# Layer 1 attention: PSUM transposes moved to a three-bank ring shared with the output turn, with ScalarE and VectorE row steps reordered

A Trainium2 kernel in raw Bass, reviewed for correctness before it was run.

## The reference

~~~python
import numpy as np
import jax
import jax.numpy as jnp
def _softmax(x, axis=-1):
    return jax.nn.softmax(x, axis=axis)
def _gelu(x):
    return jax.nn.gelu(x, approximate=True)
def _silu(x):
    return jax.nn.silu(x)
def _sigmoid(x):
    return jax.nn.sigmoid(x)
def _layernorm(x, axis=-1, eps=1e-5):
    m = jnp.mean(x, axis=axis, keepdims=True)
    v = jnp.var(x, axis=axis, keepdims=True)
    return (x - m) / jnp.sqrt(v + eps)
def _scatter_add(tgt, idx, src, axis=0):
    return tgt.at[idx].add(src)
def _segment_sum(src, seg, n):
    return jax.ops.segment_sum(src, seg, n)
kernel_name = 'mk_conv_preact_d2_conv_nchw192_122339'
def setup_inputs(seed: int = 0):
    np.random.seed(seed)
    _w = jnp.asarray
    def _rec_inputs():
        import jax
        import jax.numpy as jnp
        _gk = jax.random.key(seed)
        x = -0.001003 + 1 * jax.random.normal(jax.random.fold_in(_gk, 1), (2, 192, 64, 64), jnp.float32)
        return x
    x = _rec_inputs()
    def _L0_conv_setup():
        import jax, jax.numpy as jnp
        import numpy as np
        from jax import lax
        DIM = 192
        HEADS = 4
        EPS = 1e-12
        def _l2norm(t, axis):
            n = jnp.sqrt(jnp.sum(t * t, axis=axis, keepdims=True))
            return t / jnp.maximum(n, EPS)
        key = jax.random.key(seed)
        ks = jax.random.split(key, 8)
        b, c, h, w = (2, DIM, 64, 64)
        x = jax.random.normal(ks[0], (b, c, h, w), dtype=jnp.float32)
        w_qkv = jax.random.normal(ks[1], (3 * c, c), dtype=jnp.float32) * 0.05
        b_qkv = jax.random.normal(ks[2], (3 * c,), dtype=jnp.float32) * 0.05
        w_dw = jax.random.normal(ks[3], (3 * c, 1, 3, 3), dtype=jnp.float32) * 0.05
        b_dw = jax.random.normal(ks[4], (3 * c,), dtype=jnp.float32) * 0.05
        w_proj = jax.random.normal(ks[5], (c, c), dtype=jnp.float32) * 0.05
        b_proj = jax.random.normal(ks[6], (c,), dtype=jnp.float32) * 0.05
        temperature = jnp.ones((HEADS, 1, 1), dtype=jnp.float32)
        return {'x': x, 'w_qkv': w_qkv, 'b_qkv': b_qkv, 'w_dw': w_dw, 'b_dw': b_dw, 'w_proj': w_proj, 'b_proj': b_proj, 'temperature': temperature}
    _L0_conv_all = _L0_conv_setup()
    _L0_conv_in = {k: v for k, v in _L0_conv_all.items() if k in ('w_qkv', 'b_qkv', 'w_dw', 'b_dw', 'w_proj', 'b_proj', 'temperature', )}
    del _L0_conv_all
    def _L1_conv_setup():
        import jax, jax.numpy as jnp
        import numpy as np
        B, C, H, W = (16, 192, 48, 48)
        EPS = 1e-05
        key = jax.random.key(seed)
        ks = jax.random.split(key, 5)
        dim = C
        x = jax.random.normal(ks[0], (B, C, H, W), dtype=jnp.float32)
        ln_w = jnp.ones((dim,), dtype=jnp.float32)
        ln_b = jnp.zeros((dim,), dtype=jnp.float32)
        s = 1.0 / np.sqrt(dim)
        Wq = jax.random.uniform(ks[1], (dim, dim), jnp.float32, -s, s)
        Wk = jax.random.uniform(ks[2], (dim, dim), jnp.float32, -s, s)
        Wv = jax.random.uniform(ks[3], (dim, dim), jnp.float32, -s, s)
        w1 = jnp.ones((1,), dtype=jnp.float32)
        w2 = jnp.ones((1,), dtype=jnp.float32)
        return {'x': x, 'ln_w': ln_w, 'ln_b': ln_b, 'Wq': Wq, 'Wk': Wk, 'Wv': Wv, 'w1': w1, 'w2': w2}
    _L1_conv_all = _L1_conv_setup()
    _L1_conv_in = {k: v for k, v in _L1_conv_all.items() if k in ('ln_w', 'ln_b', 'Wq', 'Wk', 'Wv', 'w1', 'w2', )}
    del _L1_conv_all
    return {
        "x": x,
        "L0_conv_w_qkv": _L0_conv_in["w_qkv"],
        "L0_conv_b_qkv": _L0_conv_in["b_qkv"],
        "L0_conv_w_dw": _L0_conv_in["w_dw"],
        "L0_conv_b_dw": _L0_conv_in["b_dw"],
        "L0_conv_w_proj": _L0_conv_in["w_proj"],
        "L0_conv_b_proj": _L0_conv_in["b_proj"],
        "L0_conv_temperature": _L0_conv_in["temperature"],
        "L1_conv_ln_w": _L1_conv_in["ln_w"],
        "L1_conv_ln_b": _L1_conv_in["ln_b"],
        "L1_conv_Wq": _L1_conv_in["Wq"],
        "L1_conv_Wk": _L1_conv_in["Wk"],
        "L1_conv_Wv": _L1_conv_in["Wv"],
        "L1_conv_w1": _L1_conv_in["w1"],
        "L1_conv_w2": _L1_conv_in["w2"],
    }
def reference(x, L0_conv_w_qkv, L0_conv_b_qkv, L0_conv_w_dw, L0_conv_b_dw, L0_conv_w_proj, L0_conv_b_proj, L0_conv_temperature, L1_conv_ln_w, L1_conv_ln_b, L1_conv_Wq, L1_conv_Wk, L1_conv_Wv, L1_conv_w1, L1_conv_w2):
    import jax
    import jax.numpy as jnp
    def _L0_conv_ref(x, w_qkv, b_qkv, w_dw, b_dw, w_proj, b_proj, temperature):
        import jax, jax.numpy as jnp
        import numpy as np
        from jax import lax
        DIM = 192
        HEADS = 4
        EPS = 1e-12
        def _l2norm(t, axis):
            n = jnp.sqrt(jnp.sum(t * t, axis=axis, keepdims=True))
            return t / jnp.maximum(n, EPS)
        b, c, h, w = x.shape
        heads = temperature.shape[0]
        hd = c // heads
        qkv = jnp.einsum('bchw,oc->bohw', x, w_qkv) + b_qkv[None, :, None, None]
        qkv = lax.conv_general_dilated(qkv, w_dw, window_strides=(1, 1), padding=((1, 1), (1, 1)), dimension_numbers=('NCHW', 'OIHW', 'NCHW'), feature_group_count=3 * c) + b_dw[None, :, None, None]
        q, k, v = jnp.split(qkv, 3, axis=1)
        q = q.reshape(b, heads, hd, h * w)
        k = k.reshape(b, heads, hd, h * w)
        v = v.reshape(b, heads, hd, h * w)
        q = _l2norm(q, axis=2)
        k = _l2norm(k, axis=2)
        attn = jnp.einsum('bhdn,bhdm->bhnm', q, k) * temperature[None]
        attn = jax.nn.softmax(attn, axis=-1)
        out = jnp.einsum('bhnm,bhdm->bhdn', attn, v)
        out = out.reshape(b, c, h, w)
        out = jnp.einsum('bchw,oc->bohw', out, w_proj) + b_proj[None, :, None, None]
        return out
    def _L1_conv_ref(x, ln_w, ln_b, Wq, Wk, Wv, w1, w2):
        import jax, jax.numpy as jnp
        import numpy as np
        B, C, H, W = (16, 192, 48, 48)
        EPS = 1e-05
        b, c, h, w = x.shape
        xf = x.reshape(b, c, h * w).transpose(0, 2, 1)
        mu = jnp.mean(xf, axis=-1, keepdims=True)
        var = jnp.mean(jnp.square(xf - mu), axis=-1, keepdims=True)
        xn = (xf - mu) * jax.lax.rsqrt(var + EPS) * ln_w + ln_b
        Q = jnp.einsum('bnc,dc->bnd', xn, Wq)
        K = jnp.einsum('bnc,dc->bnd', xn, Wk)
        V = jnp.einsum('bnc,dc->bnd', xn, Wv)
        S = jnp.einsum('bnd,bmd->bnm', Q, K)
        attn1 = jax.nn.softmax(S, axis=-1)
        attn2 = jnp.square(jax.nn.relu(S))
        e1, e2 = (jnp.exp(w1), jnp.exp(w2))
        denom = e1 + e2
        attn = e1 / denom * attn1 + e2 / denom * attn2
        out = jnp.einsum('bnm,bmd->bnd', attn, V)
        out = out.transpose(0, 2, 1).reshape(b, c, h, w)
        return out + x
    def _gn(v, G=32, eps=1e-5):
        B_, C_, H_, W_ = v.shape
        g = v.reshape(B_, G, C_ // G, H_, W_)
        m = jnp.mean(g, axis=(2, 3, 4), keepdims=True)
        s = jnp.var(g, axis=(2, 3, 4), keepdims=True)
        return ((g - m) / jnp.sqrt(s + eps)).reshape(v.shape)
    def _ln_c(v, eps=1e-6):
        m = jnp.mean(v, axis=1, keepdims=True)
        s = jnp.var(v, axis=1, keepdims=True)
        return (v - m) / jnp.sqrt(s + eps)
    def _ln_t(v, eps=1e-5):
        m = jnp.mean(v, axis=-1, keepdims=True)
        s = jnp.var(v, axis=-1, keepdims=True)
        return (v - m) / jnp.sqrt(s + eps)
    def _to_tokens(v):
        B_, C_, H_, W_ = v.shape
        return v.reshape(B_, C_, H_ * W_).transpose(0, 2, 1)
    def _from_tokens(t, like):
        B_, C_, H_, W_ = like.shape
        return t.transpose(0, 2, 1).reshape(B_, C_, H_, W_)
    x = x + _L0_conv_ref(_gn(x), L0_conv_w_qkv, L0_conv_b_qkv, L0_conv_w_dw, L0_conv_b_dw, L0_conv_w_proj, L0_conv_b_proj, L0_conv_temperature)
    x = x + _L1_conv_ref(_gn(x), L1_conv_ln_w, L1_conv_ln_b, L1_conv_Wq, L1_conv_Wk, L1_conv_Wv, L1_conv_w1, L1_conv_w2)
    return x
_drawn_inputs = setup_inputs
def setup_inputs(seed=0):
    import zlib
    import numpy as np
    out = dict(_drawn_inputs(seed))
    spreads = {'L0_conv_temperature': (1.0, 0.6), 'L1_conv_ln_w': (1.0, 0.2), 'L1_conv_ln_b': (0.0, 0.1)}
    factors = {'L0_conv_w_qkv': 8.0}
    for name, (base, spread) in spreads.items():
        noise = np.random.default_rng([zlib.crc32(name.encode()), seed]).standard_normal(out[name].shape)
        drawn = base * np.exp(spread * noise) if base else spread * noise
        out[name] = jnp.asarray(drawn.astype(out[name].dtype))
    for name, factor in factors.items():
        out[name] = (out[name] * factor).astype(out[name].dtype)
    return out
~~~

## The kernel before

This version passed the check below.

Parts that the change does not touch are left out, as marked.

~~~python
from contextlib import ExitStack
import concourse.bass as bass
from concourse import mybir
F32 = mybir.dt.float32
F16 = mybir.dt.float16
F32R = mybir.dt.float32r
ALU = mybir.AluOpType
ACT = mybir.ActivationFunctionType
AX_X = mybir.AxisListType.X
B, C, HH, WW = 2, 192, 64, 64
N = HH * WW
HEADS, HD = 4, 48
CT, CP = 2, 96
P = 128
HALF = 64
KR = HALF + HD
CH = 512
NCH = N // CH
KT = N // P
NB = 1024
NBL = N // NB
ROWS = CH // WW
TAPS = 9
PW = WW + 2
SPLIT = 4096.0
SAFE = 60.0
TILES_PAIR = 3
PAIRS = B * HEADS // 2
CONV_OPS = 2 * TAPS
USE_FIRST = 8 + 8 + 8 + 8
USE_EVEN = 8 + 8 + 8 + 4
USE_ODD = 8 + 8 + 8 + 8 + 4
USE_PAIR = USE_EVEN + USE_ODD
DEN_AT = {1: 12, 2: 4, 3: 4}
def group_norm_and_store(nc, x, consts, z_dram):
    with ExitStack() as ctx:
        def sb(name, shape, dt=F32):
            return ctx.enter_context(nc.sbuf_tensor(name, shape, dt))
        def sem(name):
            return ctx.enter_context(nc.semaphore(name))
        NT = B * CT
# ... lines 42 to 51 left out
        ps = ctx.enter_context(nc.psum_tensor("gn_ps", [P, 2, CH], F32))
# ... lines 53 to 121 left out
def layer0(nc, z_dram, w_qkv, vecs, temperature, consts, ss_dram, rn_dram, o_dram):
    with ExitStack() as ctx:
        def sb(name, shape, dt=F32):
            return ctx.enter_context(nc.sbuf_tensor(name, shape, dt))
        def psum(name, shape):
            return ctx.enter_context(nc.psum_tensor(name, shape, F32))
        def sem(name):
            return ctx.enter_context(nc.semaphore(name))
        ZS = 4
# ... lines 131 to 190 left out
        STEPS = NBL * KT
        NCONST = 4
        with nc.Block() as block:
# ... lines 194 to 338 left out
            def _(pe):
# ... lines 340 to 363 left out
                def denominators(g, j, use):
                    n, bank = use
                    helper_free(n)
                    pe.wait_ge(acc_free, NBL * g + j + 3)
                    pe.matmul(ps_h[:, bank, :], den_sel[:, :], acc_s[:, :], start=True, stop=True).then_inc(help_full, 1)
                uses = Uses(0)
                pe.wait_ge(const_in, 16 * NCONST)
# ... lines 371 to 414 left out
                def even(i):
# ... lines 416 to 424 left out
                    head(0, 2 * i, USE_FIRST + i * USE_PAIR, 0, prep)
                def odd(i, last):
                    def prep(j, m, uses):
                        if last:
# ... lines 429 to 450 left out
            def _(dve):
                def full(n):
                    dve.wait_ge(help_full, n + 1)
                def evac_project(slot, c, use):
# ... lines 455 to 457 left out
                    dve.tensor_scalar(pad[:, rows, 1:WW + 1], ps_h[0:KR, bank, :].rearrange("p (r c) -> p r c", c=WW),
                                      vec[0:KR, slot, 0:1], None, ALU.add).then_inc(help_free, 1)
                def conv(slot, dst, tiles, n_free):
                    dve.wait_ge(help_free, n_free)
# ... lines 462 to 479 left out
                def norms(k):
                    dve.wait_ge(ss_in, 16 * k + 16)
                    if not (isinstance(k, int) and k == 0):
                        dve.wait_ge(rn_out, 16 * k)
                    dve.tensor_scalar(nrm[:, :, :], nrm[:, :, :], 1e-24, None, ALU.max).then_inc(norm_asked, 1)
                    dve.wait_ge(norm_asked, k + 1)
                    dve.wait_ge(powed, k + 1)
# ... lines 487 to 491 left out
                    dve.scalar_tensor_tensor(out=nry[:, :, :], in0=nrt[:, :, :], scalar=1.5, in1=nry[:, :, :],
                                             op0=ALU.add, op1=ALU.mult).then_inc(norm_op, 1)
                    dve.wait_ge(norm_op, 4 * k + 3)
                    dve.tensor_scalar(nry[:, :, :], nry[:, :, :], SPLIT, None, ALU.mult).then_inc(norm_op, 1)
                def split(k):
                    dve.wait_ge(rn_in, 32 * k + 32)
# ... lines 498 to 536 left out
                dve.wait_ge(const_in, 16 * NCONST)
                dve.tensor_scalar(tabs[:, :], temp[:, :], -1.0, None, ALU.mult).then_inc(vstep, 1)
                dve.wait_ge(vstep, 1)
                dve.tensor_tensor(tabs[:, :], tabs[:, :], temp[:, :], ALU.max).then_inc(vstep, 1)
                dve.wait_ge(vstep, 2)
                dve.tensor_scalar(tabs[:, :], tabs[:, :], -1.0, SAFE, ALU.mult, ALU.add).then_inc(vstep, 1)
                dve.wait_ge(vstep, 3)
                dve.tensor_scalar(tabs[:, :], tabs[:, :], 0.0, None, ALU.min)
                dve.tensor_scalar(temp[:, :], temp[:, :], 1.0 / (SPLIT * SPLIT), None, ALU.mult).then_inc(vstep, 1)
                set_cur(0, 0)
                dve.memset(u[:, :], 0.0).then_inc(vstep, 1)
# ... lines 548 to 565 left out
                def even(i):
# ... lines 567 to 587 left out
                    finish(g, 3, uses.next())
                def odd(i, last):
                    uses = Uses(USE_FIRST + i * USE_PAIR + USE_EVEN)
                    g = 2 * i + 1
# ... lines 592 to 625 left out
def layer1(nc, x, o_dram, weights, consts, m_dram, r_dram, res_dram, q_dram, out):
    with ExitStack() as ctx:
        def sb(name, shape, dt=F32, scope=None):
            return (scope or ctx).enter_context(nc.sbuf_tensor(name, shape, dt))
        def psum(name, shape):
            return ctx.enter_context(nc.psum_tensor(name, shape, F32))
        def sem(name):
            return ctx.enter_context(nc.semaphore(name))
        QB = 1024
        NQ = N // QB
        RB = KT
        GR = 4
        NG = KT // GR
        PRO = 8 * 3 + 16
        USE = PRO + RB * NQ
        RT = 2 * C // P
        gp = sb("gp", [P, CT, N])
        g = gp[0:CP, :, :]
        prob = [gp[:, s, :] for s in range(2)]
        vb = sb("vb", [P, N])
# ... lines 646 to 681 left out
        at_hi = sb("at_hi", [P, 4, GR * P], F32R)
        at_lo = sb("at_lo", [P, 4, GR * P], F32R)
        qs = sb("qs", [P, 2, 2 * RT, P], F32R)
        res = sb("res", [CP, 2, CT, P])
        ot = sb("ot", [CP, 2, CT, P])
        ps_s = psum("ps_s1", [P, 2, QB])
        ps_t = psum("ps_t1", [P, 2, CH])
        ps_o = psum("ps_o1", [P, CH])
        ps_f = psum("ps_f1", [P, CH])
        const_in = sem("const_in1")
        chunk_in = [sem(f"chunk_in{i}") for i in range(4)]
        s_full = sem("s_full")
        s_free = sem("s_free")
        stat = sem("stat")
        f_full = sem("f_full")
# ... lines 697 to 722 left out
        exped = sem("exped1")
        squared = sem("squared")
        c_op = sem("c_op")
        p_made = sem("p_made")
        t_full = sem("t_full")
        hi_made = sem("hi_made")
        lo_made = sem("lo_made")
        w_done = sem("w_done")
        ob_made = sem("ob_made")
        res_in = [sem(f"res_in{i}") for i in range(2)]
        ot_made = sem("ot_made")
        ot_out = sem("ot_out")
        ot_stored = sem("ot_stored")
        NCONST = 9
        STAT, TOK, LN = 8, 4, 4 * NCH
        FUSE = 2 + RB
        with nc.Block() as block:
            @block.sync
            def _(sp):
                for dst, src in ((wp, weights["wp"]), (wq, weights["wq"]), (wk, weights["wk"]), (wv, weights["wv"])):
                    sp.dma_start(dst[:, :, :], src).then_inc(const_in, 16)
                sp.dma_start(pvec[:, :, :], weights["pvec"]).then_inc(const_in, 16)
                sp.dma_start(mixw[:, :], weights["mix"].partition_broadcast(P)).then_inc(const_in, 16)
                sp.dma_start(group[:, :], consts["group"]).then_inc(const_in, 16)
                sp.dma_start(meanm[:, :], consts["mean"]).then_inc(const_in, 16)
                sp.dma_start(ident[:, :], consts["ident"]).then_inc(const_in, 16)
                sp.sem_inc(ot_stored, 2)
                def image(b):
                    if b:
                        sp.wait_ge(w_done, 4 + NG * RB * b)
                    for c in range(NCH):
                        s = c % 4
# ... lines 755 to 757 left out
                        for buf, src in ((o_buf, o_dram[b]), (x_buf, x[b])):
                            sp.dma_start(buf[:, s, :, :],
                                         src[:, cols].rearrange("(t p) n -> p t n", p=CP)).then_inc(chunk_in[s], 16)
                    for c in range(NCH):
                        sp.wait_ge(xg_made, NCH * b + c + 1)
# ... lines 763 to 798 left out
                    def load_q(row, s):
                        sp.wait_ge(s_full, b * USE + PRO + NQ * (row - 1))
                        sp.dma_start(qs[:, s, :, :].bitcast(F32), q_dram[:, bass.ds(row * P, P)].rearrange("(t p) n -> p t n", p=P)
                                     ).then_inc(qs_in[s], 16)
                    def load_res(row, s):
                        sp.wait_ge(ot_stored, RB * b + row + 1)
                        sp.dma_start(res[:, s, :, :], res_dram[b, :, bass.ds(row * P, P)].rearrange("(t p) n -> p t n", p=CP)
                                     ).then_inc(res_in[s], 16)
                    def store(row, s):
                        sp.wait_ge(ot_made, RB * b + row + 1)
                        sp.dma_start(out[b, :, bass.ds(row * P, P)].rearrange("(t p) n -> p t n", p=CP),
                                     ot[:, s, :, :]).then_inc(ot_out, 16)
                        sp.wait_ge(ot_out, 16 * (RB * b + row) + 16)
                        sp.sem_inc(ot_stored, 1)
                    for s in range(2):
                        sp.wait_ge(k_in[s], 6 * 16 * NCH // 2 * (b + 1))
# ... lines 815 to 833 left out
            def _(pool):
                pool.memset(mhalf[:, :], -0.5).then_inc(powed, 1)
                pool.wait_ge(powed, 1)
                pool.wait_ge(pow_asked, 1)
                pool.tensor_tensor(mix[:, 6:7], mix[:, 5:6], mhalf[:, 0:1], ALU.pow).then_inc(powed, 1)
                for b in range(B):
                    pool.wait_ge(pow_asked, 2 * b + 2)
                    pool.tensor_tensor(gst[:, 3, :], gst[:, 2, :], mhalf[0:CP, 0:CT], ALU.pow).then_inc(powed, 1)
                    pool.wait_ge(g_made, CT * b + CT)
                    for c in range(NCH):
                        cols = slice(c * CH, (c + 1) * CH)
                        pool.tensor_tensor(xg[:, :, cols], xg[:, :, cols], g[:, :, cols], ALU.add).then_inc(xg_made, 1)
                    pool.wait_ge(pow_asked, 2 * b + 3)
                    pool.tensor_tensor(ty[:, :], tv[:, :], mhalf[:, :], ALU.pow).then_inc(powed, 1)
                    for c in range(NCH):
                        pool.wait_ge(xh_made, NCH * b + c + 1)
                        pool.tensor_tensor(xs[:, c % 2, 1, :, :], g[:, :, c * CH:(c + 1) * CH],
                                           xs[:, c % 2, 0, :, :].bitcast(F32), ALU.subtract).then_inc(xl_made, 1)
                    def squares(row):
                        for c in range(NQ):
                            cols = slice(c * QB, (c + 1) * QB)
                            pool.wait_ge(relued, NQ * (RB * b + row) + c + 1)
                            pool.tensor_tensor(rn[:, cols], rn[:, cols], rn[:, cols], ALU.mult).then_inc(squared, 1)
                    with pool.Fori(0, RB) as row:
                        squares(row)
            @block.scalar
            def _(act):
                act.wait_ge(const_in, 16 * NCONST)
                act.activation(mix[:, 0:2], mixw[:, :], ACT.Exp).then_inc(mix_exp, 1)
                for b in range(B):
                    for c in range(NCH):
                        act.wait_ge(dev_made, NCH * b + c + 1)
                        if c >= 2:
                            act.wait_ge(s_full, b * USE + 16 + c - 1)
                        act.activation(sq_buf[:, c % 2, :, :], g[:, :, c * CH:(c + 1) * CH], ACT.Square).then_inc(sq_made, 1)
                    def high_x(c):
                        act.wait_ge(ln_op, LN * b + 4 * c + 4)
                        if c >= 2:
                            act.wait_ge(k_in[c % 2], 6 * 16 * (NCH // 2 * b + c // 2))
                        act.activation(xs[:, c % 2, 0, :, :], g[:, :, c * CH:(c + 1) * CH], ACT.Copy).then_inc(xh_made, 1)
                    def high_qv(c):
                        u = 24 + 2 * c
                        act.wait_ge(s_full, b * USE + u + 1)
                        if c >= 2:
                            act.wait_ge(q_out[c % 2], 4 * 16 * (NCH // 2 * b + c // 2))
                        act.activation(qst[:, c % 2, 0, :, :], ps_s[0:CP, u % 2, :].rearrange("p (t n) -> p t n", t=CT),
                                       ACT.Copy).then_inc(ph_made, 1)
                        u += 1
                        act.wait_ge(s_full, b * USE + u + 1)
                        act.activation(v_hi[:, 4 * c:4 * c + 4, :], ps_s[:, u % 2, :].rearrange("p (m d) -> p m d", m=4)[:, :, 0:C],
                                       ACT.Copy).then_inc(ph_made, 1)
                    for c in range(NCH):
                        high_x(c)
                        if c:
                            high_qv(c - 1)
                    high_qv(NCH - 1)
                    def relu(row, c, first=False):
                        cols = slice(c * QB, (c + 1) * QB)
                        act.wait_ge(s_free, b * USE + 2 + PRO + NQ * row + c + 1)
                        if not first:
                            act.wait_ge(p_made, NQ * (RB * b + row - 1) + c + 1)
                        act.activation(rn[:, cols], vb[:, cols], ACT.Relu).then_inc(relued, 1)
                    def high_group(row, j):
                        act.wait_ge(t_full, NG * (RB * b + row) + j + 1)
                        act.wait_ge(w_done, NG * (RB * b + row) + j + 1)
                        act.activation(at_hi[:, j % 4, :], ps_t[:, j % 2, :], ACT.Copy).then_inc(hi_made, 1)
                    def exp_piece(row, s, c):
                        if c == 0:
                            act.wait_ge(mx_op, 2 * (RB * b + row) + 2)
                        act.activation(prob[s][:, c * QB:(c + 1) * QB], vb[:, c * QB:(c + 1) * QB], ACT.Exp,
                                       bias=nbias[:, s:s + 1], scale=mix[:, 6:7],
                                       accum_out=sums[:, s, c:c + 1]).then_inc(exped, 1)
                    for c in range(NQ):
                        relu(0, c, True)
                    for c in range(NQ):
                        exp_piece(0, 0, c)
                    def rows(row, s, last):
                        if not last:
                            for c in range(NQ):
                                relu(row + 1, c)
                        for j in range(NG):
                            high_group(row, j)
                            if 1 <= j <= NQ and not last:
                                exp_piece(row + 1, 1 - s, j - 1)
                    with act.Fori(0, RB // 2 - 1) as r:
                        rows(2 * r, 0, False)
                        rows(2 * r + 1, 1, False)
                    rows(RB - 2, 0, False)
                    rows(RB - 1, 1, True)
            @block.tensor
            def _(pe):
                pe.wait_ge(const_in, 16 * NCONST)
                pe.sem_inc(w_done, 4)
                for o in range(CT):
                    for t in range(CT):
                        ins = pe.matmul(ps_f[0:CP, o * C:(o + 1) * C], wq[:, t, o * CP:(o + 1) * CP], wk[:, t, :],
                                        start=(t == 0), stop=(t == CT - 1))
                ins.then_inc(f_full, 1)
                for b in range(B):
                    n = [0]
                    def pair_free():
                        n[0] += 1
# ... lines 936 to 943 left out
                                ins = pe.matmul(ps_s[0:CP, i, o * CH:(o + 1) * CH], wp[:, t, o * CP:(o + 1) * CP],
                                                o_buf[:, s, t, :], start=(t == 0), stop=(t == CT - 1))
                        ins.then_inc(s_full, 1)
                    pe.wait_ge(wqk_set, 1)
                    for j, src in enumerate((0, 2)):
                        pe.wait_ge(stat, (STAT + NCH) * b + NCH + (2 if j == 0 else 6))
                        pe.matmul(ps_f[0:CP, j * 8:j * 8 + CT], group[:, :], gst[:, src, :], start=True, stop=True).then_inc(f_full, 1)
                    pe.wait_ge(g_made, CT * b + CT)
                    for c in range(NCH):
                        i = pair_free()
                        for t in range(CT):
                            ins = pe.matmul(ps_s[0:CP, i, 0:CH], meanm[:, :], g[:, t, c * CH:(c + 1) * CH],
                                            start=(t == 0), stop=(t == CT - 1))
# ... lines 957 to 978 left out
                    def scores(row, s, j):
                        pe.wait_ge(qs_in[s], 16 * (RB // 2 * b + j + 1))
                        for c in range(NQ):
                            pe.wait_ge(s_free, b * USE + PRO + NQ * row + c + 1)
                            for h in range(2):
                                cols = slice(c * QB + h * CH, c * QB + (h + 1) * CH)
                                terms = [(0, 0), (3, 0), (1, 1), (4, 1), (2, 2)]
                                for t, (qt, ktile) in enumerate(terms):
                                    ins = pe.matmul(ps_s[:, c % 2, h * CH:(h + 1) * CH], qs[:, s, qt, :], kst[:, ktile, cols],
                                                    start=(t == 0), stop=(t == len(terms) - 1))
                            ins.then_inc(s_full, 1)
                    def transpose_group(row, s, j):
                        pe.wait_ge(lo_made, NG * (RB * b + row) + j + 1)
                        if j % 2 == 0:
                            pe.wait_ge(p_made, NQ * (RB * b + row) + j // 2 + 1)
                        for m in range(GR):
                            cols = slice((j * GR + m) * P, (j * GR + m + 1) * P)
                            ins = pe.transpose(ps_t[:, j % 2, m * P:(m + 1) * P], prob[s][:, cols], ident[:, :])
                        ins.then_inc(t_full, 1)
                    def weigh_group(row, j):
                        pe.wait_ge(lo_made, NG * (RB * b + row) + j + 3)
                        if j == 0:
                            pe.wait_ge(ob_made, RB * b + row + 1)
                        for m in range(GR):
                            kt = j * GR + m
                            for t, (a, vp) in enumerate(((at_hi, v_hi), (at_hi, v_lo), (at_lo, v_hi))):
                                ins = pe.matmul(ps_o[:, 0:C], a[:, j % 4, m * P:(m + 1) * P], vp[:, kt, :],
                                                start=(kt == 0 and t == 0), stop=(kt == KT - 1 and t == 2))
                        ins.then_inc(w_done, 1)
                    def weigh(row, s):
                        transpose_group(row, s, 0)
                        transpose_group(row, s, 1)
                        for j in range(NG):
                            weigh_group(row, j)
                            if j + 2 < NG:
                                transpose_group(row, s, j + 2)
                    def turn_output(row):
                        pe.wait_ge(ob_made, RB * b + row + 2)
                        for t in range(CT):
                            ins = pe.transpose(ps_f[0:CP, t * P:(t + 1) * P], ob[:, t * CP:(t + 1) * CP], ident[:, :])
                        ins.then_inc(f_full, 1)
                    for s in range(2):
                        pe.wait_ge(k_in[s], 6 * 16 * NCH // 2 * (b + 1))
                    scores(0, 0, 0)
                    scores(1, 1, 0)
                    weigh(0, 0)
                    with pe.Fori(0, RB // 2 - 1) as r:
# ... lines 1026 to 1032 left out
                    weigh(RB - 1, 1)
                    turn_output(RB - 1)
            @block.vector
            def _(dve):
                dve.sem_inc(s_free, 2)
                dve.sem_inc(ob_made, 1)
                dve.sem_inc(lo_made, 2)
                dve.wait_ge(const_in, 16 * NCONST)
                m = [0]
                def mix_step(ins):
                    m[0] += 1
                    ins.then_inc(mix_op, 1)
                    dve.wait_ge(mix_op, m[0])
# ... lines 1046 to 1048 left out
                mix_step(dve.tensor_scalar(mix[:, 4:6], mix[:, 0:2], mix[:, 3:4], None, ALU.mult))
                dve.tensor_scalar(mix[:, 5:6], mix[:, 5:6], 1e-30, None, ALU.max).then_inc(pow_asked, 1)
                dve.wait_ge(pow_asked, 1)
                dve.wait_ge(powed, 2)
                mix_step(dve.scalar_tensor_tensor(out=mtmp[:, 0:1], in0=mix[:, 5:6], scalar=-0.5, in1=mix[:, 6:7], op0=ALU.mult, op1=ALU.mult))
                mix_step(dve.tensor_tensor(mtmp[:, 1:2], mtmp[:, 0:1], mix[:, 6:7], ALU.mult))
                mix_step(dve.scalar_tensor_tensor(out=mix[:, 6:7], in0=mtmp[:, 1:2], scalar=1.5, in1=mix[:, 6:7], op0=ALU.add, op1=ALU.mult))
                mix_step(dve.tensor_tensor(mix[:, 7:8], mix[:, 5:6], mix[:, 6:7], ALU.mult))
                dve.wait_ge(f_full, 1)
                dve.tensor_scalar(wqk[:, :, :], ps_f[0:CP, 0:CT * C].rearrange("p (t c) -> p t c", t=CT), mix[0:CP, 7:8], None,
                                  ALU.mult).then_inc(wqk_set, 1)
                for b in range(B):
                    n = [0]
                    st = [(STAT + NCH) * b]
                    def full():
                        n[0] += 1
                        dve.wait_ge(s_full, b * USE + n[0])
                        return (n[0] - 1) % 2
                    def stat_step(ins):
                        st[0] += 1
                        ins.then_inc(stat, 1)
# ... lines 1070 to 1082 left out
                        stat_step(ins)
                    for t in range(CT):
                        ins = dve.bn_aggr(mv[:, t, :], stats[:, t, :, :].rearrange("p c s -> p (c s)"))
                    stat_step(ins)
                    stat_step(dve.tensor_copy(gst[:, 0, :], mv[:, :, 0]))
                    dve.wait_ge(f_full, 1 + FUSE * b + 1)
                    stat_step(dve.tensor_tensor(gst[:, 1, :], gst[:, 0, :], ps_f[0:CP, 0:CT], ALU.subtract))
                    stat_step(dve.tensor_copy(gst[:, 0, :], ps_f[0:CP, 0:CT]))
                    stat_step(dve.tensor_tensor(gst[:, 1, :], gst[:, 1, :], gst[:, 1, :], ALU.mult))
                    stat_step(dve.tensor_tensor(gst[:, 2, :], gst[:, 1, :], mv[:, :, 1], ALU.add))
                    dve.wait_ge(f_full, 1 + FUSE * b + 2)
                    dve.tensor_scalar(gst[:, 2, :], ps_f[0:CP, 8:8 + CT], 1e-5, None, ALU.add).then_inc(pow_asked, 1)
                    dve.wait_ge(pow_asked, 2 * b + 2)
                    dve.wait_ge(powed, 2 * b + 3)
                    stat_step(dve.scalar_tensor_tensor(out=gst[:, 4, :], in0=gst[:, 2, :], scalar=-0.5, in1=gst[:, 3, :],
                                                       op0=ALU.mult, op1=ALU.mult))
                    stat_step(dve.tensor_tensor(gst[:, 4, :], gst[:, 4, :], gst[:, 3, :], ALU.mult))
                    dve.scalar_tensor_tensor(out=gst[:, 3, :], in0=gst[:, 4, :], scalar=1.5, in1=gst[:, 3, :],
                                             op0=ALU.add, op1=ALU.mult).then_inc(g_ready, 1)
                    dve.wait_ge(g_ready, b + 1)
                    for t in range(CT):
                        dve.tensor_scalar(g[:, t, :], xg[:, t, :], gst[:, 0, t:t + 1], gst[:, 3, t:t + 1],
                                          ALU.subtract, ALU.mult).then_inc(g_made, 1)
                    dve.wait_ge(g_made, CT * b + CT)
                    for c in range(NCH):
# ... lines 1108 to 1119 left out
                    if b:
                        dve.wait_ge(r_out, 16 * b)
                    dve.tensor_scalar(tv[:, :], tv[:, :], 1e-5, None, ALU.add).then_inc(pow_asked, 1)
                    dve.wait_ge(pow_asked, 2 * b + 3)
                    dve.wait_ge(powed, 2 * b + 4)
                    dve.scalar_tensor_tensor(out=tt[:, :], in0=tv[:, :], scalar=-0.5, in1=ty[:, :],
# ... lines 1126 to 1129 left out
                    dve.scalar_tensor_tensor(out=ty[:, :], in0=tt[:, :], scalar=1.5, in1=ty[:, :],
                                             op0=ALU.add, op1=ALU.mult).then_inc(tok, 2)
                    dve.wait_ge(r_in, 16 * b + 16)
                    def low_qv(c):
                        i = full()
                        dve.wait_ge(ph_made, 2 * (NCH * b + c) + 1)
                        dve.tensor_tensor(qst[:, c % 2, 1, :, :], ps_s[0:CP, i, :].rearrange("p (t n) -> p t n", t=CT),
                                          qst[:, c % 2, 0, :, :].bitcast(F32), ALU.subtract).then_inc(ql_made, 1)
                        dve.wait_ge(ql_made, NCH * b + c + 1)
                        dve.sem_inc(s_free, 1)
                        i = full()
                        dve.wait_ge(ph_made, 2 * (NCH * b + c) + 2)
                        dve.tensor_tensor(v_lo[:, 4 * c:4 * c + 4, :], ps_s[:, i, :].rearrange("p (m d) -> p m d", m=4)[:, :, 0:C],
                                          v_hi[:, 4 * c:4 * c + 4, :].bitcast(F32), ALU.subtract).then_inc(s_free, 1)
                    for c in range(NCH):
                        cols = slice(c * CH, (c + 1) * CH)
# ... lines 1146 to 1148 left out
                        for t in range(CT):
                            dve.wait_ge(ln_op, LN * b + 4 * c + 1 + t)
                            dve.tensor_scalar(g[:, t, cols], g[:, t, cols], pvec[:, t, 2:3], None, ALU.add).then_inc(ln_op, 1)
                        if c > 0:
                            low_qv(c - 1)
                    low_qv(NCH - 1)
                    def take_piece(row, s, c):
                        dve.wait_ge(s_full, b * USE + PRO + NQ * row + c + 1)
                        if b or not isinstance(row, int) or row:
                            dve.wait_ge(exped, NQ * (RB * b + row - 1) + c + 1)
                        dve.tensor_scalar(vb[:, c * QB:(c + 1) * QB], ps_s[:, c % 2, :], 1.0, None, ALU.mult, ALU.max,
                                          accum_out=mx[:, s, c:c + 1]).then_inc(s_free, 1)
                    def maximum(row, s):
                        dve.wait_ge(s_free, b * USE + PRO + NQ * row + NQ + 2)
                        dve.tensor_reduce(nbias[:, s:s + 1], mx[:, s, :], AX_X, ALU.max, negate=True).then_inc(mx_op, 1)
                        dve.wait_ge(mx_op, 2 * (RB * b + row) + 1)
                        dve.tensor_scalar(nbias[:, s:s + 1], nbias[:, s:s + 1], mix[:, 6:7], None, ALU.mult).then_inc(mx_op, 1)
                    def coefficient(row, s):
                        at = 3 * (RB * b + row)
                        dve.wait_ge(exped, NQ * (RB * b + row) + NQ)
                        dve.tensor_reduce(coef[:, s:s + 1], sums[:, s, :], AX_X, ALU.add).then_inc(c_op, 1)
                        dve.wait_ge(c_op, at + 1)
                        dve.reciprocal(coef[:, s:s + 1], coef[:, s:s + 1]).then_inc(c_op, 1)
                        dve.wait_ge(c_op, at + 2)
                        dve.tensor_scalar(coef[:, s:s + 1], coef[:, s:s + 1], mix[:, 4:5], None, ALU.mult).then_inc(c_op, 1)
                        dve.wait_ge(c_op, at + 3)
                    def combine(row, s, c):
                        cols = slice(c * QB, (c + 1) * QB)
                        dve.wait_ge(squared, NQ * (RB * b + row) + c + 1)
                        dve.scalar_tensor_tensor(out=prob[s][:, cols], in0=prob[s][:, cols], scalar=coef[:, s:s + 1],
                                                 in1=rn[:, cols], op0=ALU.mult, op1=ALU.add).then_inc(p_made, 1)
                    def low_group(row, j):
                        dve.wait_ge(hi_made, NG * (RB * b + row) + j + 1)
                        dve.tensor_tensor(at_lo[:, j % 4, :], ps_t[:, j % 2, :], at_hi[:, j % 4, :].bitcast(F32),
                                          ALU.subtract).then_inc(lo_made, 1)
                    def copy_output(row):
                        dve.wait_ge(w_done, 4 + NG * (RB * b + row) + NG)
                        dve.tensor_copy(ob[:, :], ps_o[:, 0:C]).then_inc(ob_made, 1)
                    def add_output(row, s, j):
                        dve.wait_ge(f_full, 1 + FUSE * b + 2 + row + 1)
                        dve.wait_ge(res_in[s], 16 * (RB // 2 * b + j + 1))
                        dve.wait_ge(ot_stored, RB * b + row + 1)
                        dve.tensor_tensor(ot[:, s, :, :], ps_f[0:CP, 0:CT * P].rearrange("p (t n) -> p t n", t=CT),
                                          res[:, s, :, :], ALU.add).then_inc(ot_made, 1)
                    def while_scores(row, s, last):
                        nxt = row + 1
                        if not last:
                            take_piece(nxt, 1 - s, 0)
                        combine(row, s, 2)
                        if not last:
                            take_piece(nxt, 1 - s, 1)
                        combine(row, s, 3)
                        if not last:
                            take_piece(nxt, 1 - s, 2)
                            take_piece(nxt, 1 - s, 3)
                            maximum(nxt, 1 - s)
                    def while_products(row, s, last):
                        for j in range(NG):
                            low_group(row, j)
                            if j == 5 and not last:
                                coefficient(row + 1, 1 - s)
                            if j == 6 and not last:
                                combine(row + 1, 1 - s, 0)
                        if not last:
                            combine(row + 1, 1 - s, 1)
                        copy_output(row)
                    for c in range(NQ):
                        take_piece(0, 0, c)
                    maximum(0, 0)
                    coefficient(0, 0)
                    combine(0, 0, 0)
                    combine(0, 0, 1)
                    while_scores(0, 0, False)
                    while_products(0, 0, False)
                    with dve.Fori(0, RB // 2 - 1) as r:
                        while_scores(2 * r + 1, 1, False)
                        add_output(2 * r, 0, r)
                        while_products(2 * r + 1, 1, False)
# ... lines 1227 to 1233 left out
TILE_BLOCKS = [(0, 4), (8, 9), (1, 5), (2, 6), (10, 11), (3, 7)]
def build(nc, a, out):
    consts = {k: a[k] for k in ("group", "mean", "ident", "ones_blk", "den_sel")}
    z_dram = nc.dram_tensor("z_scratch", [B, C, N], F32, kind="Internal").ap()
    ss_dram = nc.dram_tensor("ss_scratch", [2, N], F32, kind="Internal").ap()
    rn_dram = nc.dram_tensor("rn_scratch", [2, N], F32, kind="Internal").ap()
    o_dram = nc.dram_tensor("o_scratch", [B * HEADS, HD, N], F32, kind="Internal").ap()
    m_dram = nc.dram_tensor("m_scratch", [1, N], F32, kind="Internal").ap()
    r_dram = nc.dram_tensor("r_scratch", [1, N], F32, kind="Internal").ap()
    res_dram = nc.dram_tensor("res_scratch", [B, C, N], F32, kind="Internal").ap()
    q_dram = nc.dram_tensor("q_scratch", [4 * C, N], F32, kind="Internal").ap()
# ... lines 1245 to 1249 left out
def kernel(x, L0_conv_w_qkv, L0_conv_b_qkv, L0_conv_w_dw, L0_conv_b_dw, L0_conv_w_proj, L0_conv_b_proj,
# ... lines 1251 to 1290 left out
    for name, value in inputs.items():
        value = np.ascontiguousarray(value)
        arrays[f"in_{name}"] = value
        aps[name] = nc.dram_tensor(f"in_{name}", value.shape, mybir.dt.from_np(value.dtype), kind="ExternalInput").ap()
    out = nc.dram_tensor("out", [B, C, N], F32, kind="ExternalOutput").ap()
# ... lines 1296 to 1299 left out
~~~

## The change

The change gives up the separate `ps_f` bank and spends it on a third transpose bank, so that TensorE can run three transposed groups ahead of the high/low split instead of two. The prologue's small matmuls move into `ps_o`. Each row's output transpose becomes one more turn of the `ps_t` ring, numbered by `turn(b, row, j)` and tracked by `t_full` and `t_free`. One `relu` piece, the `exp` pieces and the `combine` pieces are shifted to later points in the row, to balance ScalarE and VectorE around the deeper ring.

~~~diff
--- before.py
+++ after.py
@@ -635,8 +635,10 @@
         NQ = N // QB
         RB = KT
         GR = 4
         NG = KT // GR
+        TR = 3
+        TU = NG + 1
         PRO = 8 * 3 + 16
         USE = PRO + RB * NQ
         RT = 2 * C // P
         gp = sb("gp", [P, CT, N])
@@ -684,11 +686,10 @@
         qs = sb("qs", [P, 2, 2 * RT, P], F32R)
         res = sb("res", [CP, 2, CT, P])
         ot = sb("ot", [CP, 2, CT, P])
         ps_s = psum("ps_s1", [P, 2, QB])
-        ps_t = psum("ps_t1", [P, 2, CH])
+        ps_t = psum("ps_t1", [P, TR, CH])
         ps_o = psum("ps_o1", [P, CH])
-        ps_f = psum("ps_f1", [P, CH])
         const_in = sem("const_in1")
         chunk_in = [sem(f"chunk_in{i}") for i in range(4)]
         s_full = sem("s_full")
         s_free = sem("s_free")
@@ -725,18 +726,19 @@
         c_op = sem("c_op")
         p_made = sem("p_made")
         t_full = sem("t_full")
         hi_made = sem("hi_made")
-        lo_made = sem("lo_made")
+        t_free = sem("t_free")
         w_done = sem("w_done")
         ob_made = sem("ob_made")
         res_in = [sem(f"res_in{i}") for i in range(2)]
-        ot_made = sem("ot_made")
         ot_out = sem("ot_out")
         ot_stored = sem("ot_stored")
         NCONST = 9
         STAT, TOK, LN = 8, 4, 4 * NCH
-        FUSE = 2 + RB
+        FUSE = 2
+        def turn(b, row, j):
+            return TU * (RB * b + row) + 1 + j
         with nc.Block() as block:
             @block.sync
             def _(sp):
                 for dst, src in ((wp, weights["wp"]), (wq, weights["wq"]), (wk, weights["wk"]), (wv, weights["wv"])):
@@ -804,9 +806,9 @@
                         sp.wait_ge(ot_stored, RB * b + row + 1)
                         sp.dma_start(res[:, s, :, :], res_dram[b, :, bass.ds(row * P, P)].rearrange("(t p) n -> p t n", p=CP)
                                      ).then_inc(res_in[s], 16)
                     def store(row, s):
-                        sp.wait_ge(ot_made, RB * b + row + 1)
+                        sp.wait_ge(t_free, TR + turn(b, row + 1, -1) + 1)
                         sp.dma_start(out[b, :, bass.ds(row * P, P)].rearrange("(t p) n -> p t n", p=CP),
                                      ot[:, s, :, :]).then_inc(ot_out, 16)
                         sp.wait_ge(ot_out, 16 * (RB * b + row) + 16)
                         sp.sem_inc(ot_stored, 1)
@@ -893,11 +895,11 @@
                         if not first:
                             act.wait_ge(p_made, NQ * (RB * b + row - 1) + c + 1)
                         act.activation(rn[:, cols], vb[:, cols], ACT.Relu).then_inc(relued, 1)
                     def high_group(row, j):
-                        act.wait_ge(t_full, NG * (RB * b + row) + j + 1)
+                        act.wait_ge(t_full, turn(b, row, j) + 1)
                         act.wait_ge(w_done, NG * (RB * b + row) + j + 1)
-                        act.activation(at_hi[:, j % 4, :], ps_t[:, j % 2, :], ACT.Copy).then_inc(hi_made, 1)
+                        act.activation(at_hi[:, j % 4, :], ps_t[:, (j + 1) % TR, :], ACT.Copy).then_inc(hi_made, 1)
                     def exp_piece(row, s, c):
                         if c == 0:
                             act.wait_ge(mx_op, 2 * (RB * b + row) + 2)
                         act.activation(prob[s][:, c * QB:(c + 1) * QB], vb[:, c * QB:(c + 1) * QB], ACT.Exp,
@@ -908,14 +910,16 @@
                     for c in range(NQ):
                         exp_piece(0, 0, c)
                     def rows(row, s, last):
                         if not last:
-                            for c in range(NQ):
+                            for c in range(NQ - 1):
                                 relu(row + 1, c)
                         for j in range(NG):
                             high_group(row, j)
-                            if 1 <= j <= NQ and not last:
-                                exp_piece(row + 1, 1 - s, j - 1)
+                            if j == 1 and not last:
+                                relu(row + 1, NQ - 1)
+                            if 2 <= j < 2 + NQ and not last:
+                                exp_piece(row + 1, 1 - s, j - 2)
                     with act.Fori(0, RB // 2 - 1) as r:
                         rows(2 * r, 0, False)
                         rows(2 * r + 1, 1, False)
                     rows(RB - 2, 0, False)
@@ -923,11 +927,12 @@
             @block.tensor
             def _(pe):
                 pe.wait_ge(const_in, 16 * NCONST)
                 pe.sem_inc(w_done, 4)
+                pe.sem_inc(t_full, 1)
                 for o in range(CT):
                     for t in range(CT):
-                        ins = pe.matmul(ps_f[0:CP, o * C:(o + 1) * C], wq[:, t, o * CP:(o + 1) * CP], wk[:, t, :],
+                        ins = pe.matmul(ps_o[0:CP, o * C:(o + 1) * C], wq[:, t, o * CP:(o + 1) * CP], wk[:, t, :],
                                         start=(t == 0), stop=(t == CT - 1))
                 ins.then_inc(f_full, 1)
                 for b in range(B):
                     n = [0]
@@ -946,9 +951,9 @@
                         ins.then_inc(s_full, 1)
                     pe.wait_ge(wqk_set, 1)
                     for j, src in enumerate((0, 2)):
                         pe.wait_ge(stat, (STAT + NCH) * b + NCH + (2 if j == 0 else 6))
-                        pe.matmul(ps_f[0:CP, j * 8:j * 8 + CT], group[:, :], gst[:, src, :], start=True, stop=True).then_inc(f_full, 1)
+                        pe.matmul(ps_o[0:CP, j * 8:j * 8 + CT], group[:, :], gst[:, src, :], start=True, stop=True).then_inc(f_full, 1)
                     pe.wait_ge(g_made, CT * b + CT)
                     for c in range(NCH):
                         i = pair_free()
                         for t in range(CT):
@@ -987,17 +992,17 @@
                                     ins = pe.matmul(ps_s[:, c % 2, h * CH:(h + 1) * CH], qs[:, s, qt, :], kst[:, ktile, cols],
                                                     start=(t == 0), stop=(t == len(terms) - 1))
                             ins.then_inc(s_full, 1)
                     def transpose_group(row, s, j):
-                        pe.wait_ge(lo_made, NG * (RB * b + row) + j + 1)
+                        pe.wait_ge(t_free, turn(b, row, j) + 1)
                         if j % 2 == 0:
                             pe.wait_ge(p_made, NQ * (RB * b + row) + j // 2 + 1)
                         for m in range(GR):
                             cols = slice((j * GR + m) * P, (j * GR + m + 1) * P)
-                            ins = pe.transpose(ps_t[:, j % 2, m * P:(m + 1) * P], prob[s][:, cols], ident[:, :])
+                            ins = pe.transpose(ps_t[:, (j + 1) % TR, m * P:(m + 1) * P], prob[s][:, cols], ident[:, :])
                         ins.then_inc(t_full, 1)
                     def weigh_group(row, j):
-                        pe.wait_ge(lo_made, NG * (RB * b + row) + j + 3)
+                        pe.wait_ge(t_free, TR + turn(b, row, j) + 1)
                         if j == 0:
                             pe.wait_ge(ob_made, RB * b + row + 1)
                         for m in range(GR):
                             kt = j * GR + m
@@ -1005,19 +1010,20 @@
                                 ins = pe.matmul(ps_o[:, 0:C], a[:, j % 4, m * P:(m + 1) * P], vp[:, kt, :],
                                                 start=(kt == 0 and t == 0), stop=(kt == KT - 1 and t == 2))
                         ins.then_inc(w_done, 1)
                     def weigh(row, s):
-                        transpose_group(row, s, 0)
-                        transpose_group(row, s, 1)
+                        for j in range(TR):
+                            transpose_group(row, s, j)
                         for j in range(NG):
                             weigh_group(row, j)
-                            if j + 2 < NG:
-                                transpose_group(row, s, j + 2)
+                            if j + TR < NG:
+                                transpose_group(row, s, j + TR)
                     def turn_output(row):
                         pe.wait_ge(ob_made, RB * b + row + 2)
+                        pe.wait_ge(t_free, turn(b, row + 1, -1) + 1)
                         for t in range(CT):
-                            ins = pe.transpose(ps_f[0:CP, t * P:(t + 1) * P], ob[:, t * CP:(t + 1) * CP], ident[:, :])
-                        ins.then_inc(f_full, 1)
+                            ins = pe.transpose(ps_t[0:CP, 0, t * P:(t + 1) * P], ob[:, t * CP:(t + 1) * CP], ident[:, :])
+                        ins.then_inc(t_full, 1)
                     for s in range(2):
                         pe.wait_ge(k_in[s], 6 * 16 * NCH // 2 * (b + 1))
                     scores(0, 0, 0)
                     scores(1, 1, 0)
@@ -1035,9 +1041,9 @@
             @block.vector
             def _(dve):
                 dve.sem_inc(s_free, 2)
                 dve.sem_inc(ob_made, 1)
-                dve.sem_inc(lo_made, 2)
+                dve.sem_inc(t_free, TR + 1)
                 dve.wait_ge(const_in, 16 * NCONST)
                 m = [0]
                 def mix_step(ins):
                     m[0] += 1
@@ -1054,9 +1060,9 @@
                 mix_step(dve.tensor_tensor(mtmp[:, 1:2], mtmp[:, 0:1], mix[:, 6:7], ALU.mult))
                 mix_step(dve.scalar_tensor_tensor(out=mix[:, 6:7], in0=mtmp[:, 1:2], scalar=1.5, in1=mix[:, 6:7], op0=ALU.add, op1=ALU.mult))
                 mix_step(dve.tensor_tensor(mix[:, 7:8], mix[:, 5:6], mix[:, 6:7], ALU.mult))
                 dve.wait_ge(f_full, 1)
-                dve.tensor_scalar(wqk[:, :, :], ps_f[0:CP, 0:CT * C].rearrange("p (t c) -> p t c", t=CT), mix[0:CP, 7:8], None,
+                dve.tensor_scalar(wqk[:, :, :], ps_o[0:CP, 0:CT * C].rearrange("p (t c) -> p t c", t=CT), mix[0:CP, 7:8], None,
                                   ALU.mult).then_inc(wqk_set, 1)
                 for b in range(B):
                     n = [0]
                     st = [(STAT + NCH) * b]
@@ -1085,14 +1091,14 @@
                         ins = dve.bn_aggr(mv[:, t, :], stats[:, t, :, :].rearrange("p c s -> p (c s)"))
                     stat_step(ins)
                     stat_step(dve.tensor_copy(gst[:, 0, :], mv[:, :, 0]))
                     dve.wait_ge(f_full, 1 + FUSE * b + 1)
-                    stat_step(dve.tensor_tensor(gst[:, 1, :], gst[:, 0, :], ps_f[0:CP, 0:CT], ALU.subtract))
-                    stat_step(dve.tensor_copy(gst[:, 0, :], ps_f[0:CP, 0:CT]))
+                    stat_step(dve.tensor_tensor(gst[:, 1, :], gst[:, 0, :], ps_o[0:CP, 0:CT], ALU.subtract))
+                    stat_step(dve.tensor_copy(gst[:, 0, :], ps_o[0:CP, 0:CT]))
                     stat_step(dve.tensor_tensor(gst[:, 1, :], gst[:, 1, :], gst[:, 1, :], ALU.mult))
                     stat_step(dve.tensor_tensor(gst[:, 2, :], gst[:, 1, :], mv[:, :, 1], ALU.add))
                     dve.wait_ge(f_full, 1 + FUSE * b + 2)
-                    dve.tensor_scalar(gst[:, 2, :], ps_f[0:CP, 8:8 + CT], 1e-5, None, ALU.add).then_inc(pow_asked, 1)
+                    dve.tensor_scalar(gst[:, 2, :], ps_o[0:CP, 8:8 + CT], 1e-5, None, ALU.add).then_inc(pow_asked, 1)
                     dve.wait_ge(pow_asked, 2 * b + 2)
                     dve.wait_ge(powed, 2 * b + 3)
                     stat_step(dve.scalar_tensor_tensor(out=gst[:, 4, :], in0=gst[:, 2, :], scalar=-0.5, in1=gst[:, 3, :],
                                                        op0=ALU.mult, op1=ALU.mult))
@@ -1178,47 +1184,41 @@
                         dve.scalar_tensor_tensor(out=prob[s][:, cols], in0=prob[s][:, cols], scalar=coef[:, s:s + 1],
                                                  in1=rn[:, cols], op0=ALU.mult, op1=ALU.add).then_inc(p_made, 1)
                     def low_group(row, j):
                         dve.wait_ge(hi_made, NG * (RB * b + row) + j + 1)
-                        dve.tensor_tensor(at_lo[:, j % 4, :], ps_t[:, j % 2, :], at_hi[:, j % 4, :].bitcast(F32),
-                                          ALU.subtract).then_inc(lo_made, 1)
+                        dve.tensor_tensor(at_lo[:, j % 4, :], ps_t[:, (j + 1) % TR, :], at_hi[:, j % 4, :].bitcast(F32),
+                                          ALU.subtract).then_inc(t_free, 1)
                     def copy_output(row):
                         dve.wait_ge(w_done, 4 + NG * (RB * b + row) + NG)
                         dve.tensor_copy(ob[:, :], ps_o[:, 0:C]).then_inc(ob_made, 1)
                     def add_output(row, s, j):
-                        dve.wait_ge(f_full, 1 + FUSE * b + 2 + row + 1)
+                        dve.wait_ge(t_full, turn(b, row + 1, -1) + 1)
                         dve.wait_ge(res_in[s], 16 * (RB // 2 * b + j + 1))
                         dve.wait_ge(ot_stored, RB * b + row + 1)
-                        dve.tensor_tensor(ot[:, s, :, :], ps_f[0:CP, 0:CT * P].rearrange("p (t n) -> p t n", t=CT),
-                                          res[:, s, :, :], ALU.add).then_inc(ot_made, 1)
+                        dve.tensor_tensor(ot[:, s, :, :], ps_t[0:CP, 0, 0:CT * P].rearrange("p (t n) -> p t n", t=CT),
+                                          res[:, s, :, :], ALU.add).then_inc(t_free, 1)
                     def while_scores(row, s, last):
-                        nxt = row + 1
+                        for c in range(NQ):
+                            if c:
+                                combine(row, s, c)
+                            if c and not last:
+                                take_piece(row + 1, 1 - s, c - 1)
                         if not last:
-                            take_piece(nxt, 1 - s, 0)
-                        combine(row, s, 2)
-                        if not last:
-                            take_piece(nxt, 1 - s, 1)
-                        combine(row, s, 3)
-                        if not last:
-                            take_piece(nxt, 1 - s, 2)
-                            take_piece(nxt, 1 - s, 3)
-                            maximum(nxt, 1 - s)
+                            take_piece(row + 1, 1 - s, NQ - 1)
+                            maximum(row + 1, 1 - s)
                     def while_products(row, s, last):
                         for j in range(NG):
                             low_group(row, j)
-                            if j == 5 and not last:
+                            if j == 6 and not last:
                                 coefficient(row + 1, 1 - s)
-                            if j == 6 and not last:
-                                combine(row + 1, 1 - s, 0)
                         if not last:
-                            combine(row + 1, 1 - s, 1)
+                            combine(row + 1, 1 - s, 0)
                         copy_output(row)
                     for c in range(NQ):
                         take_piece(0, 0, c)
                     maximum(0, 0)
                     coefficient(0, 0)
                     combine(0, 0, 0)
-                    combine(0, 0, 1)
                     while_scores(0, 0, False)
                     while_products(0, 0, False)
                     with dve.Fori(0, RB // 2 - 1) as r:
                         while_scores(2 * r + 1, 1, False)
~~~

## The check

The check is the build for the chip, then a run in the instruction-level simulator with its race detector on. The run must end, and the outputs must be finite and agree with the reference within bounds. The ways it can end:

A. it passes
B. a data race: two accesses to the same memory (SBUF, PSUM or DRAM) that nothing orders, a PSUM bank conflict among them
C. a semaphore race: a wait that different increments can meet, or an increment or clear that is not ordered with a wait and can change what the wait sees
D. deadlock or hang: instructions wait on each other for ever, whether the build finds the cycle, the simulator stops, or the run times out
E. NaN or inf turns up in an output or on the way
F. wrong values: finite, but they differ from the reference by more than the check allows
G. a read of memory that was never written or still holds another tile's data, or an access out of bounds
H. the build refuses the kernel: no space, an operand or instruction that the hardware rules do not allow, or a check of the builder such as low-precision accumulation
I. the chip stops the program with an error

## The review, before the run

**PSUM space.** `ps_s` takes 4 banks, `ps_t` `[P, 3, 512]` takes 3 and `ps_o` takes 1. That makes exactly 8, and every ring slot is a whole bank.

**Ring numbering.** `TU = 9`, a multiple of `TR = 3`. Group j therefore always uses slot `(j + 1) % TR`, and the output turn (`j = -1`) always uses slot 0.
- `t_free` starts at 4 and equals `TR + k + 1` once turn k is freed.
- A writer of turn k waits for `k + 1`, meaning turn k-3 is freed. `turn_output(row)` thus waits for group 5 of the same row, the previous user of slot 0.
- Transpose j=2 of the next row waits for `add_output(row)`.
- `t_full` starts at 1 for the dummy turn 0 and reads k+1 after turn k. Its final value is 1 + 576 = 577, which is what the last `add_output` waits for.
- `t_free` ends at 580 = 3 + 576 + 1, which is the last `store` wait.
- Image 1 continues at turn 288, the output turn of row 31 of image 0.

**One incrementer per semaphore.** Only TensorE raises `t_full` and only VectorE raises `t_free`. VectorE order is low groups 0..7, then `add_output(row)`, then the next row's low groups, which matches turn order. The middle of the TensorE loop is not shown. `turn_output(row)` must still precede `weigh(row+1)`, because the old VectorE order already put `add_output(row)` before the low groups that `weigh(row+1)` needs.

**Slot readers.** ScalarE reads after `t_full`. VectorE reads the same bank after `hi_made`, and only then raises `t_free`. TensorE rewrites after that, so no two engines share a bank unordered.

**`at_hi` / `at_lo`, four slots.** `high_group` waits for `w_done` at g+1, which means group g-4 is consumed. `weigh_group` waits for `TR + turn + 1`, which means its own low part is done. The TensorE order T0 T1 T2 W0 T3 W1 … has no cycle with this: H4's `w_done` wait needs only W0.

**`ps_o` sharing.**
- The `wq`/`wk` product is read before `wqk_set`, and TensorE waits for that before the group matmuls.
- The second group matmul waits for `stat` +6, after both reads of the first result.
- TensorE waits for `g_made` before going on, which follows the last read of columns 8:10.
- Image 1's group matmuls follow `turn_output(31)`, which waited for `ob_made` 33, so `copy_output(31)` has read the bank.
- Nothing else writes `ps_o` during a weigh chain. The Trainium skill's PSUM page says a first matmul clears written-bits over its whole bank, and the transposes lie in other banks.

**`f_full`.** It now counts 1 + 2 per image, which agrees with `FUSE = 2`.

**Reordered work and deadlock.**
- `combine(row,1)` now opens `while_scores`. It needs `relu(row,1)`, issued during ScalarE's previous row.
- `relu(row+1,3)` after high group 1 needs `take_piece(row+1,3)` and `combine(row,3)`. Both precede `low_group(row,0)` on VectorE, so ScalarE cannot stall it.
- `coefficient(row+1)` after low group 6 needs the fourth `exp` piece, issued after high group 5.
- `scores(row+1)` pieces 2 and 3 need `take_piece(row+1, 0)` and `(row+1, 1)`, which depend only on finished `exp` and square work.
- Transpose j=2 waits for `combine(row,1)` and `add_output(row-1)`. Neither needs anything later on TensorE.
- Row 0 has its `combine(0,0)`, and `while_scores` supplies pieces 1..3. The last row does all four combines.

**`vb`, `rn`, `prob`.** All `relu` pieces still precede the `exp` pieces of their row, so `exped` covers both readers of `vb`. `p_made` guards `rn`. `exp` writes the other `prob` half only after a `t_full` of the current row.

**Output store.** `store` waits for `TR + turn(b, row+1, -1) + 1`, exactly `add_output(row)`. Reuse of `ot` still waits for `ot_stored`.

**Numerics.** The arithmetic and matmul terms are unchanged. `add_output` reads only the 96 partitions that were written.

**Least trusted place.** The joint slot-0 cycle of output turn, `add_output` and group 2 relies on loop lines not shown. A stale name there would also fail the build.

A 87%, B 4%, C 2%, D 3%, E 0.5%, F 1%, G 0.5%, H 1.5%, I 0.5%.

Forecast: A

## The result

The version passed the check.

## Why

The check passed. The version before also passed, so only what the change touches needs an account, and the arithmetic in it is unchanged.

**Ring numbers.** `turn(b, row, j)` gives each row `TU = NG + 1 = 9` turns, and 9 is a multiple of `TR = 3`. The fixed slot `(j + 1) % TR` therefore equals the turn number modulo 3 in every row of both images.

VectorE's `dve.sem_inc(t_free, TR + 1)` starts the count at 4, and releasing turn k brings it to k + 4. A writer's `turn(b, row, j) + 1` is then the release of turn k - 3, the last user of the same bank. The output turn of row r is 9(r + 1). It waits for turn 9r + 6, which is group 5 in slot 0. Group 2 of the next row waits for the output turn itself. With a turn count per row that is not a multiple of 3, the waits of the output turn and of groups 0 and 1 after it would have guarded a different bank from the one written.

**Store.** `sp.wait_ge(t_free, TR + turn(b, row + 1, -1) + 1)` is met exactly by `add_output(row)`. Without the `TR` it would have been met at group 5's release, and `ot` could have been sent before it was written.

**Readers in a shared bank.** ScalarE reads after `t_full`, VectorE after `hi_made`, and only VectorE raises `t_free`. TensorE's rewrite is thus behind both readers.

**`ps_o`.** It now also carries what `ps_f` held in the prologue.
- The weight product is read before `wqk_set`.
- The second group matmul waits for `stat` +6, which lies after the two reads of the first result, at +3 and +4.
- TensorE then waits for `g_made`, behind the read of columns 8:10.
- In image 1, `turn_output(31)` has already waited for `ob_made` 33, which `copy_output(31)` makes.

**Deadlock.** Transpose j=2 of a row now depends on `add_output` of the row before. The old code already had this dependence: its wait on `lo_made` meant `low_group(row, 0)`, which follows that `add_output` in VectorE's order.

The third early transpose also needs `combine(row, 1)`, which now opens `while_scores` and waits on `squared` for a piece whose `relu` ScalarE issues before the row's high groups. `relu(row + 1, NQ - 1)` sits after `high_group(row, 1)`. It needs `combine(row, 3)` and `take_piece(row + 1, 3)`, both ahead of the row's first `low_group` on VectorE. `coefficient` comes after low group 6, and its fourth `exp` piece is issued after high group 5.

**`vb` and `rn`.** Each `take_piece(row + 1, c)` follows `combine(row, c)`, which follows the square and so the `relu` of that piece. `exped` covers the other reader of `vb`. `p_made` still counts pieces 0 to 3 in order.

**What is not settled.** The middle of TensorE's and SyncE's row loops and the end of VectorE's program are left out. Their order is inferred from the old dependencies and from the pass. No run leaves out any one wait, so the slips named here are reasoned (not run). Whether the third bank saves time is also not shown.

## On a chip

The Trainium skill's page "PSUM — Partial Sum Buffer" says that two engines on one bank and quadrant at once raise an error and can return wrong data, so the three-bank ring depends on the same semaphores there; no chip run is shown. Nothing shown settles the speed on a chip, or how closely the float32r split and the activation tables there match the simulator.

## The review in hindsight

The forecast was right. The deciding step was the ring count: `TU = 9`, "a multiple of `TR = 3`", followed by checking that a writer of turn k waits for the release of turn k-3. It carried this through to the final values 577 and 580 and across the image boundary at turn 288. That closed the three users of slot 0 and the `store` wait together.

One doubt could have been narrowed with an argument the review already had: that the old VectorE order put `add_output(row)` before the low groups that `weigh(row+1)` needs. The review named "The joint slot-0 cycle of output turn, `add_output` and group 2" as least trusted, because loop lines are not shown. The old `transpose_group` wait on `lo_made` already put group 2 of a row behind the previous row's `add_output` through VectorE's order. The new wait therefore adds no new dependence between them. For the odd rows that can be read from the printed loop, where `add_output(2 * r, 0, r)` stands before `while_products(2 * r + 1, 1, False)`; the even rows' lines are left out.

## What to carry to other kernels

When separate buffers with separate semaphores are merged into one ring with one counter, write the counter's value after turn k, then check each writer's wait as "release of turn k minus ring depth" and each wait for a turn's finished result as the release of turn k itself. If the slot index is fixed per loop trip, check that the turns per trip are a multiple of the ring depth, and carry the numbers across the outer loop to the last wait. When a PSUM bank takes over another's work, list its readers in order and find the wait that puts each before the next matmul; by the Trainium skill's PSUM page a first matmul clears the written-bits of the whole bank in the quadrants it writes.
